# Layer-0 first-norm statistics and roots rescheduled across Pool, DVE and ACT, with the second batch's load issued earlier

A Trainium2 kernel in raw Bass, reviewed for correctness before it was run.

## The reference

~~~python
import numpy as np
import jax
import jax.numpy as jnp
def _softmax(x, axis=-1):
    return jax.nn.softmax(x, axis=axis)
def _gelu(x):
    return jax.nn.gelu(x, approximate=True)
def _silu(x):
    return jax.nn.silu(x)
def _sigmoid(x):
    return jax.nn.sigmoid(x)
def _layernorm(x, axis=-1, eps=1e-05):
    m = jnp.mean(x, axis=axis, keepdims=True)
    v = jnp.var(x, axis=axis, keepdims=True)
    return (x - m) / jnp.sqrt(v + eps)
def _scatter_add(tgt, idx, src, axis=0):
    return tgt.at[idx].add(src)
def _segment_sum(src, seg, n):
    return jax.ops.segment_sum(src, seg, n)
kernel_name = 'mk_adaln_d2_jaxref_r8_f9ac0c'
def setup_inputs(seed: int=0):
    np.random.seed(seed)
    _w = jnp.asarray
    def _L0_attn_setup():
        import jax, jax.numpy as jnp
        import numpy as np
        D_MODEL = 128
        D_K = 128
        LN_EPS = 1e-05
        key = jax.random.key(seed)
        k1, k2, k3 = jax.random.split(key, 3)
        B, N = (4, 1024)
        J = jax.random.normal(k1, (B, N, D_MODEL), dtype=jnp.float32)
        s = 1.0 / np.sqrt(D_MODEL)
        W_Q = jax.random.uniform(k2, (D_K, D_MODEL), jnp.float32, -s, s)
        W_K = jax.random.uniform(k3, (D_K, D_MODEL), jnp.float32, -s, s)
        gamma = jnp.ones((D_MODEL,), jnp.float32)
        beta = jnp.zeros((D_MODEL,), jnp.float32)
        return {'J': J, 'W_Q': W_Q, 'W_K': W_K, 'gamma': gamma, 'beta': beta}
    _L0_attn_in = _L0_attn_setup()
    def _L0_ffn_setup():
        import jax, jax.numpy as jnp
        import numpy as np
        NUM_EXPERTS = 8
        TOP_K = 2
        D = 128
        H = 4 * D
        B, S = (4, 256)
        key = jax.random.key(seed)
        ks = jax.random.split(key, 8)
        s = 0.02
        return {'x': jax.random.normal(ks[0], (B, S, D), dtype=jnp.float32), 'gate_w': jax.random.normal(ks[1], (NUM_EXPERTS, D), dtype=jnp.float32) * s, 'gate_b': jnp.zeros((NUM_EXPERTS,), dtype=jnp.float32), 'w1': jax.random.normal(ks[2], (NUM_EXPERTS, D, H), dtype=jnp.float32) * s, 'b1': jnp.zeros((NUM_EXPERTS, H), dtype=jnp.float32), 'w2': jax.random.normal(ks[3], (NUM_EXPERTS, H, D), dtype=jnp.float32) * s, 'b2': jnp.zeros((NUM_EXPERTS, D), dtype=jnp.float32)}
    _L0_ffn_in = _L0_ffn_setup()
    _L0_c = _w((lambda *s: np.random.randn(*s).astype(np.float32) * 0.05)(4, 128))
    _L0_wmod = _w((lambda *s: np.random.randn(*s).astype(np.float32) * 0.05)(128, 6 * 128) * 128 ** (-0.5))
    def _L1_attn_setup():
        import jax, jax.numpy as jnp
        import numpy as np
        HEADS = 16
        DIM_HEAD = 64
        ANCHORS = 64
        DIM = 128
        INNER = HEADS * DIM_HEAD
        SCALE = DIM_HEAD ** (-0.5)
        key = jax.random.key(seed)
        ks = jax.random.split(key, 5)
        b, n = (8, 512)
        x = jax.random.normal(ks[0], (b, n, DIM), dtype=jnp.float32)
        W_emb = jax.random.normal(ks[1], (2 * INNER, DIM), dtype=jnp.float32) * DIM ** (-0.5)
        W_anchor = jax.random.normal(ks[2], (ANCHORS, DIM_HEAD), dtype=jnp.float32) * DIM_HEAD ** (-0.5)
        W_out = jax.random.normal(ks[3], (DIM, INNER), dtype=jnp.float32) * INNER ** (-0.5)
        b_out = jnp.zeros((DIM,), dtype=jnp.float32)
        return {'x': x, 'W_emb': W_emb, 'W_anchor': W_anchor, 'W_out': W_out, 'b_out': b_out}
    _L1_attn_in = _L1_attn_setup()
    def _L1_ffn_setup():
        import jax, jax.numpy as jnp
        import numpy as np
        D_IN, D_HID = (128, 512)
        def _ternary(key, shape):
            return jax.random.randint(key, shape, -1, 2).astype(jnp.float32)
        def _tlin(x, w, s):
            return jnp.einsum('bsi,oi->bso', x, w) * s
        key = jax.random.key(seed)
        ks = jax.random.split(key, 12)
        inv = lambda fan: 1.0 / np.sqrt(fan).astype(np.float32)
        return {'x': jax.random.normal(ks[0], (4, 256, D_IN), dtype=jnp.float32), 'w1_w': _ternary(ks[1], (D_HID, D_IN)), 'w1_s': jax.random.uniform(ks[2], (D_HID,), dtype=jnp.float32) * inv(D_IN), 'w2_w': _ternary(ks[3], (D_HID, D_IN)), 'w2_s': jax.random.uniform(ks[4], (D_HID,), dtype=jnp.float32) * inv(D_IN), 'h1_w': _ternary(ks[5], (D_HID, D_HID)), 'h1_s': jax.random.uniform(ks[6], (D_HID,), dtype=jnp.float32) * inv(D_HID), 'h2_w': _ternary(ks[7], (D_HID, D_HID)), 'h2_s': jax.random.uniform(ks[8], (D_HID,), dtype=jnp.float32) * inv(D_HID), 'w3_w': _ternary(ks[9], (D_IN, D_HID)), 'w3_s': jax.random.uniform(ks[10], (D_IN,), dtype=jnp.float32) * inv(D_HID)}
    _L1_ffn_in = _L1_ffn_setup()
    _L1_c = _w((lambda *s: np.random.randn(*s).astype(np.float32) * 0.05)(4, 128))
    _L1_wmod = _w((lambda *s: np.random.randn(*s).astype(np.float32) * 0.05)(128, 6 * 128) * 128 ** (-0.5))
    _d = {'L0_attn_J': _L0_attn_in['J'], 'L0_attn_W_Q': _L0_attn_in['W_Q'], 'L0_attn_W_K': _L0_attn_in['W_K'], 'L0_attn_gamma': _L0_attn_in['gamma'], 'L0_attn_beta': _L0_attn_in['beta'], 'L0_ffn_gate_w': _L0_ffn_in['gate_w'], 'L0_ffn_gate_b': _L0_ffn_in['gate_b'], 'L0_ffn_w1': _L0_ffn_in['w1'], 'L0_ffn_b1': _L0_ffn_in['b1'], 'L0_ffn_w2': _L0_ffn_in['w2'], 'L0_ffn_b2': _L0_ffn_in['b2'], 'L0_c': _L0_c, 'L0_wmod': _L0_wmod, 'L1_attn_W_emb': _L1_attn_in['W_emb'], 'L1_attn_W_anchor': _L1_attn_in['W_anchor'], 'L1_attn_W_out': _L1_attn_in['W_out'], 'L1_attn_b_out': _L1_attn_in['b_out'], 'L1_ffn_w1_w': _L1_ffn_in['w1_w'], 'L1_ffn_w1_s': _L1_ffn_in['w1_s'], 'L1_ffn_w2_w': _L1_ffn_in['w2_w'], 'L1_ffn_w2_s': _L1_ffn_in['w2_s'], 'L1_ffn_h1_w': _L1_ffn_in['h1_w'], 'L1_ffn_h1_s': _L1_ffn_in['h1_s'], 'L1_ffn_h2_w': _L1_ffn_in['h2_w'], 'L1_ffn_h2_s': _L1_ffn_in['h2_s'], 'L1_ffn_w3_w': _L1_ffn_in['w3_w'], 'L1_ffn_w3_s': _L1_ffn_in['w3_s'], 'L1_c': _L1_c, 'L1_wmod': _L1_wmod}
    _x0 = _d['L0_attn_J']
    _d['L0_attn_J'] = jax.random.normal(jax.random.fold_in(jax.random.key(seed), 1), (4, 1024, 128), dtype=_x0.dtype)
    del _x0
    return _d
def reference(L0_attn_J, L0_attn_W_Q, L0_attn_W_K, L0_attn_gamma, L0_attn_beta, L0_ffn_gate_w, L0_ffn_gate_b, L0_ffn_w1, L0_ffn_b1, L0_ffn_w2, L0_ffn_b2, L0_c, L0_wmod, L1_attn_W_emb, L1_attn_W_anchor, L1_attn_W_out, L1_attn_b_out, L1_ffn_w1_w, L1_ffn_w1_s, L1_ffn_w2_w, L1_ffn_w2_s, L1_ffn_h1_w, L1_ffn_h1_s, L1_ffn_h2_w, L1_ffn_h2_s, L1_ffn_w3_w, L1_ffn_w3_s, L1_c, L1_wmod):
    def _L0_attn_ref(J, W_Q, W_K, gamma, beta):
        import jax, jax.numpy as jnp
        import numpy as np
        D_MODEL = 128
        D_K = 128
        LN_EPS = 1e-05
        Q = jnp.einsum('bnd,kd->bnk', J, W_Q)
        K = jnp.einsum('bnd,kd->bnk', J, W_K)
        M = jnp.einsum('bnk,bnd->bkd', K, J)
        J_new = jnp.einsum('bnk,bkd->bnd', Q, M) / jnp.sqrt(jnp.float32(D_K)) + J
        mu = jnp.mean(J_new, axis=-1, keepdims=True)
        var = jnp.mean(jnp.square(J_new - mu), axis=-1, keepdims=True)
        return (J_new - mu) * jax.lax.rsqrt(var + LN_EPS) * gamma + beta
    def _L0_ffn_ref(x, gate_w, gate_b, w1, b1, w2, b2):
        import jax, jax.numpy as jnp
        import numpy as np
        NUM_EXPERTS = 8
        TOP_K = 2
        D = 128
        H = 4 * D
        B, S = (4, 256)
        orig_shape = x.shape
        xf = x.reshape(-1, orig_shape[-1])
        gates = xf @ gate_w.T + gate_b
        weights, indices = jax.lax.top_k(gates, TOP_K)
        weights = jax.nn.softmax(weights, axis=-1)
        out = jnp.zeros_like(xf)
        for e in range(NUM_EXPERTS):
            w_e = jnp.sum(weights * (indices == e), axis=-1, keepdims=True)
            h = jax.nn.gelu(xf @ w1[e] + b1[e], approximate=False)
            out = out + w_e * (h @ w2[e] + b2[e])
        return out.reshape(orig_shape)
    def _L1_attn_ref(x, W_emb, W_anchor, W_out, b_out):
        import jax, jax.numpy as jnp
        import numpy as np
        HEADS = 16
        DIM_HEAD = 64
        ANCHORS = 64
        DIM = 128
        INNER = HEADS * DIM_HEAD
        SCALE = DIM_HEAD ** (-0.5)
        b, n, _ = x.shape
        emb = x @ W_emb.T
        qk, v = jnp.split(emb, 2, axis=-1)
        qk = qk.reshape(b, n, HEADS, DIM_HEAD).transpose(0, 2, 1, 3)
        v = v.reshape(b, n, HEADS, DIM_HEAD).transpose(0, 2, 1, 3)
        anchor_B = qk @ W_anchor.T * SCALE
        attn = jax.nn.softmax(anchor_B, axis=-1)
        s = jnp.sum(attn, axis=-2)
        recip = s ** (-1.0)
        recip = jnp.where(jnp.isinf(recip), 0.0, recip)
        out = jnp.einsum('bhna,bhnd->bhad', attn, v)
        out = recip[..., None] * out
        out = jnp.einsum('bhna,bhad->bhnd', attn, out)
        out = out.transpose(0, 2, 1, 3).reshape(b, n, INNER)
        return out @ W_out.T + b_out
    def _L1_ffn_ref(x, w1_w, w1_s, w2_w, w2_s, h1_w, h1_s, h2_w, h2_s, w3_w, w3_s):
        import jax, jax.numpy as jnp
        import numpy as np
        D_IN, D_HID = (128, 512)
        def _ternary(key, shape):
            return jax.random.randint(key, shape, -1, 2).astype(jnp.float32)
        def _tlin(x, w, s):
            return jnp.einsum('bsi,oi->bso', x, w) * s
        h = jax.nn.silu(_tlin(x, w1_w, w1_s)) * _tlin(x, w2_w, w2_s)
        h = jax.nn.gelu(_tlin(h, h1_w, h1_s), approximate=False)
        h = jax.nn.gelu(_tlin(h, h2_w, h2_s), approximate=False)
        return _tlin(h, w3_w, w3_s)
    x = L0_attn_J
    mod = (_silu(L0_c) @ L0_wmod).reshape(L0_c.shape[0], 6, 1, -1)
    sa, ca, ga, sb, cb, gb = (mod[:, 0], mod[:, 1], mod[:, 2], mod[:, 3], mod[:, 4], mod[:, 5])
    ga = (2 * (ga >= 0) - 1) * jnp.maximum(jnp.abs(ga), 0.25)
    gb = (2 * (gb >= 0) - 1) * jnp.maximum(jnp.abs(gb), 0.25)
    h = _layernorm(x, axis=-1) * (1 + ca) + sa
    x = x + ga * _L0_attn_ref(h, L0_attn_W_Q, L0_attn_W_K, L0_attn_gamma, L0_attn_beta)
    h = _layernorm(x, axis=-1) * (1 + cb) + sb
    x = x + gb * _L0_ffn_ref(h, L0_ffn_gate_w, L0_ffn_gate_b, L0_ffn_w1, L0_ffn_b1, L0_ffn_w2, L0_ffn_b2)
    mod = (_silu(L1_c) @ L1_wmod).reshape(L1_c.shape[0], 6, 1, -1)
    sa, ca, ga, sb, cb, gb = (mod[:, 0], mod[:, 1], mod[:, 2], mod[:, 3], mod[:, 4], mod[:, 5])
    ga = (2 * (ga >= 0) - 1) * jnp.maximum(jnp.abs(ga), 0.25)
    gb = (2 * (gb >= 0) - 1) * jnp.maximum(jnp.abs(gb), 0.25)
    h = _layernorm(x, axis=-1) * (1 + ca) + sa
    x = x + ga * _L1_attn_ref(h, L1_attn_W_emb, L1_attn_W_anchor, L1_attn_W_out, L1_attn_b_out)
    h = _layernorm(x, axis=-1) * (1 + cb) + sb
    x = x + gb * _L1_ffn_ref(h, L1_ffn_w1_w, L1_ffn_w1_s, L1_ffn_w2_w, L1_ffn_w2_s, L1_ffn_h1_w, L1_ffn_h1_s, L1_ffn_h2_w, L1_ffn_h2_s, L1_ffn_w3_w, L1_ffn_w3_s)
    return x
_drawn_inputs = setup_inputs
def setup_inputs(seed=0):
    import zlib
    import numpy as np
    out = dict(_drawn_inputs(seed))
    spreads = {'L0_attn_gamma': (1.0, 0.2),
     'L0_attn_beta': (0.0, 0.1),
     'L0_ffn_gate_b': (0.0, 0.1),
     'L0_ffn_b1': (0.0, 0.1),
     'L0_ffn_b2': (0.0, 0.1),
     'L1_attn_b_out': (0.0, 0.1)}
    factors = {}
    for name, (base, spread) in spreads.items():
        noise = np.random.default_rng([zlib.crc32(name.encode()), seed]).standard_normal(out[name].shape)
        drawn = base * np.exp(spread * noise) if base else spread * noise
        out[name] = jnp.asarray(drawn.astype(out[name].dtype))
    for name, factor in factors.items():
        out[name] = (out[name] * factor).astype(out[name].dtype)
    return out
~~~

## The kernel before

This version passed the check below.

Parts that the change does not touch are left out, as marked.

~~~python
import itertools
from contextlib import ExitStack
import concourse.bass as bass
from concourse import mybir
ALU = mybir.AluOpType
ACT = mybir.ActivationFunctionType
F32 = mybir.dt.float32
F32R = mybir.dt.float32r
I32 = mybir.dt.int32
U32 = mybir.dt.uint32
X = mybir.AxisListType.X
B, N, D = 4, 1024, 128
T = N // 128
G, GT = 2, 4
GW = GT * 128
E, HC = 8, 4
H, DH, A = 16, 64, 64
AC = H * A // 128
EPS = 1e-5
ACT_HI = (0, 2)
TOP_K = 2
REGION = B * N + GW
HW = GW // 2
WIDE, HALVES = B * N * TOP_K // GW, E - 1
NT = WIDE + HALVES
TILE_ORDER = [16, 0, 1, 17, 2, 3, 4, 18, 5, 6, 7, 19, 8, 9, 10, 20, 11, 12, 13, 21, 14, 15, 22]
DUMMY = E * REGION
LATE_LOADS = 10
REST_FROM = 4
NCOL = 9
C1A0, SA0, C1B0, SB0, GA1, GABO, C1B1, SB1, GBS3 = range(NCOL)
NROW = 5
R_GG, R_GBETA, R_GB0, R_C1A1, R_SA1 = range(NROW)
TINY = 2.938737e-39
TAKEN = -3.0e38
ROOT_BITS = 1597463007.0
PREP_STEPS, MAIN_STEPS = 12, 84
# ... lines 38 to 82 left out
def build(nc, ins, out):
    ctx = ExitStack()
    with ctx:
        def sb(name, shape, dt=F32):
            return ctx.enter_context(nc.sbuf_tensor(name, shape, dt))
        def sem(name):
            return ctx.enter_context(nc.semaphore(name))
# ... lines 90 to 135 left out
        LNS = ("L0a", "L0i", "L0b", "L1a", "L1b")
# ... lines 137 to 216 left out
        ps = ctx.enter_context(nc.psum_tensor("ps", [128, 8, 512], F32))
        scratch = nc.dram_tensor("rows_by_batch", (B, NROW * 128), F32, kind="Internal").ap()
        wsplit = nc.dram_tensor("w_split", (E, 128, 2048), F32, kind="Internal").ap()
        disp = nc.dram_tensor("rows_by_expert", (DUMMY + GW, 128), F32, kind="Internal").ap()
        ydisp = nc.dram_tensor("y_by_expert", ((2 * WIDE + HALVES) * HW, 128), F32, kind="Internal").ap()
        gs2, ts, cs, bs, tiles_ = range(G), range(T), range(HC), range(B), range(NT)
        bgs = [(b, g) for b in bs for g in gs2]
        l_mod, l_mod1, l_ln, l_small, l_rows, l_rows1, l_scr, l_ffn, l_emb, l_dummy, l_pad = (sem(n) for n in
            ("mod_loaded", "mod1_loaded", "gamma_beta_loaded", "small_loaded", "rows_loaded", "rows1_loaded", "rows_written",
             "ffn_loaded", "emb_loaded", "dummy_written", "pads_written"))
        l_x = [sem(f"x_loaded{b}") for b in bs]
        l_w = [sem(f"w_loaded{q}") for q in range(2)]
        w_stored = [sem(f"w_stored{q}") for q in range(2)]
        scattered = [sem(f"scattered{b}") for b in range(2)]
        u_pool, u_silu = sem("consts_made"), sem("silu_made")
        pe_setup = Once(sem("pe_setup"), ["cols0", "raw0", "raw1", "ww", "rows", "cols", "rest"])
        dve_setup = Once(sem("dve_setup"), ["modt0", "wwt", "consts", "rows1", "rows", "modt", "jv", "rest", "flag"])
        act_raw, pool_rows, pool_mod = Once(sem("act_raw"), range(2)), sem("pool_rows"), sem("pool_mod")
        pool_beta = sem("pool_beta")
# ... lines 236 to 239 left out
        pe_zT, pe_h0 = Once(sem("pe_zT"), bgs), Once(sem("pe_h0"), bgs)
        pe_gram, pe_P = Once(sem("pe_gram"), bs), Once(sem("pe_P"), bs)
        pe_raw, pe_jn = Once(sem("pe_raw"), bgs), Once(sem("pe_jn"), bgs)
        pe_zbT, pe_h1 = Once(sem("pe_zbT"), bgs), Once(sem("pe_h1"), bgs)
        pe_gate, pe_rank, pe_cnt = Once(sem("pe_gate"), bs), Once(sem("pe_rank"), bs), sem("pe_cnt")
        act_z, act_zb = Once(sem("act_z"), bgs[1:]), Once(sem("act_zb"), bgs[1:])
        dve_z = Once(sem("dve_z"), ["z", "zb"])
        act_h0T, act_h0 = Once(sem("act_h0T"), bgs), Once(sem("act_h0"), bgs)
        act_h1T, act_h1 = Once(sem("act_h1T"), bgs), Once(sem("act_h1"), bgs)
        act_gs, act_th = Once(sem("act_gs"), bs), Once(sem("act_th"), bs)
        dve_var = {k: Once(sem(f"dve_var_{k}"), bs) for k in ("L0a", "L0i", "L0b")}
        dve_nmr = {k: Once(sem(f"dve_nmr_{k}"), bs) for k in ("L0a", "L0b")}
        POOL_ROOTS = {"L0a": 3, "L0i": 2, "L0b": 1}
        pool_rs = {k: Once(sem(f"pool_rs_{k}"), range(n)) for k, n in POOL_ROOTS.items()}
        dve_pm, dve_pcat = Once(sem("dve_pm"), bs), Once(sem("dve_pcat"), bs)
        dve_x1 = Once(sem("dve_x1"), bgs)
        dve_gap, dve_sel, dve_w = (Once(sem(n), bs) for n in ("dve_gap", "dve_sel", "dve_w"))
        dve_rank, dve_pos = Once(sem("dve_rank"), bs), Once(sem("dve_pos"), bs)
        dve_tot, dve_meta, dve_ypos = Once(sem("dve_tot"), bs), sem("dve_meta"), sem("dve_ypos")
        jcs = [(j, c) for j in tiles_ for c in cs]
        m_w1 = [sem(f"m_w1_{s}") for s in range(3)]
        m_w2 = [sem(f"m_w2_{s}") for s in range(3)]
        m_x = [sem(f"m_x{s}") for s in range(3)]
        y_stored = [sem(f"y_stored{s}") for s in range(2)]
        mp_x, mp_f, mp_s, mp_y = (Once(sem(n), o) for n, o in
# ... lines 265 to 272 left out
        def loaded(sems, j):
            return sems[j % len(sems)], 16 * (j // len(sems) + 1)
        out_stored = [[sem(f"out_stored{i}{g}") for g in gs2] for i in range(2)]
        gathered = [sem(f"gathered{s}") for s in spans(0)]
        pe_res = Events(sem("pe_res"), [("A", 0), ("h3T", 0), ("A", 1), ("h3T", 1), ("F", 0), ("F", 1)])
        pe_h2T = Spans(sem("pe_h2T"))
        pe_logits = Events(sem("pe_logits"), ts)
        pe_maxT = Events(sem("pe_maxT"), ts)
        pe_shift = Events(sem("pe_shift"), ts)
        pe_z = Events(sem("pe_z"), ts)
        pe_attnT = Events(sem("pe_attnT"), [(t, h) for t in ts for h in range(2)])
        pe_fin = Events(sem("pe_fin"), ["s"] + [("C", j) for j in range(4)] + [("O", g) for g in gs2])
        def ffn_jobs(g, part):
# ... lines 286 to 292 left out
        act_hT = Spans(sem("act_hT"))
        act_maxT = Events(sem("act_maxT"), ts)
        act_exp = Events(sem("act_exp"), ts)
        act_attnT = Events(sem("act_attnT"), [(t, h) for t in ts for h in range(2)])
        act_zs = Events(sem("act_zs"), ["z"])
        act_y = Events(sem("act_y"), [("A", 0), ("A", 1), ("F", 0), ("F", 1)])
# ... lines 299 to 302 left out
        for k in ("L1a", "L1b"):
            for n, d in (("dve_var", var), ("dve_norm", norm), ("pool_rs", root)):
                ev = Events(sem(f"{n}_{k}"), gs2) if k == "L1b" else Spans(sem(f"{n}_{k}"))
                d[k] = ev
# ... lines 307 to 325 left out
        REST_PARTS = [(fab, 0), (fh1, 0), (fh1, 1024), (fh2, 0), (fh2, 1024), (fy, 0)]
        HT_BANKS = (6, 7, 0, 0)
        def hT_place(s, b):
            n = 128 * len(span(s, b))
            return (s, s, slice(0, n)) if b else (HT_BANKS[s], s // G, slice(s % G * n, (s % G + 1) * n))
        def all_gathered(s, b):
            return gathered[s], 16 * TOP_K * (len(span(s, 0)) + GT * b)
        sets = {(0, "ab"): 0, (0, "h1"): 1, (1, "ab"): 0, (0, "h2"): 2, (1, "h1"): 1, (1, "h2"): 0}
        set_free = {(0, "ab"): (pe_fin, ("O", 1)), (0, "h1"): (pe_fin, ("O", 1)),
# ... lines 335 to 337 left out
        FFN_BANKS = 6
# ... lines 339 to 348 left out
        GATES, RANKS, COUNTS = slice(0, T * E), slice(T * E, 2 * T * E), slice(2 * T * E, 2 * T * E + E)
# ... lines 350 to 354 left out
        def over_tiles(row, b, n):
            return rows[:, b, row, :].unsqueeze(1).broadcast_to([128, n, 128])
        block = ctx.enter_context(nc.Block())
        def by_tile(ap):
            return ap.rearrange("(p t) d -> p t d", t=T)
        @block.sync
        def _(sp):
            def load(dst, src, s):
                sp.dma_start(dst, src).then_inc(s, 16)
            for ev in every:
                if ev.credit():
                    sp.sem_inc(ev.sem, ev.credit())
            load(silu[:, :], ins["cT"], l_mod)
            load(xa[:, 0], by_tile(ins["x"][0]), l_x[0])
            load(wm[:, 0, :], ins["wmod"][:, 0:768], l_mod)
            load(wm[:, 1, :], ins["wmod"][:, 768:1536], l_mod1)
            load(gb_rows[0:B, 0, :], ins["gamma"].partition_broadcast(B), l_ln)
            load(gb_rows[0:B, 1, :], ins["beta"].partition_broadcast(B), l_ln)
            for dst, src in [(wkq[:, 0, :], ins["W_K"]), (wkq[:, 1, :], ins["W_Q"]), (gatew[:, :], ins["gate_w"]),
                             (bout[:, :], ins["b_out"]), (fs[:, :], ins["scales"]), (b1[:, :], ins["b1"]),
                             (b2[:, :], ins["b2"]), (gateb[:, :], ins["gate_b"].partition_broadcast(128))]:
                load(dst, src, l_small)
            for b in range(1, B):
                load(xa[:, b], by_tile(ins["x"][b]), l_x[b])
            def expert_weights(q):
                for i, w in enumerate(("w1", "w2")):
                    load(raw[q % 2][:, i].rearrange("p e n -> p (e n)"), ins[w][:, q * 1024:(q + 1) * 1024], l_w[q % 2])
            expert_weights(0)
            for i, s in enumerate((l_rows, l_rows1)):
                r = (slice(0, R_GB0), slice(R_GB0, NROW))[i]
                there = scratch.rearrange("b (r d) -> b r d", r=NROW)[:, r, :]
                sp.wait_ge(*(dve_setup.done("rows1") if i else (pool_rows, 1)))
                load(there, all_rows[0:B, r], l_scr)
                sp.wait_ge(l_scr, 16 * (i + 1))
                load(rows[:, :, r, :], there.partition_broadcast(128), s)
            expert_weights(1)
            sp.wait_ge(u_pool, 10)
            load(disp[DUMMY:DUMMY + GW, :].rearrange("(p i) d -> p i d", i=GT), zeros[:, :, :], l_dummy)
            for q in range(4):
                sp.wait_ge(*(w_lo if q else pool_lo).done((q, 1)))
                load(wsplit[2 * q:2 * q + 2].rearrange("e p n -> p e n"),
                     f(parts[q % 2][:, :, :, :, :]).rearrange("p e w s n -> p e (w s n)"), w_stored[q % 2])
                if q + 2 < 4:
                    expert_weights(q + 2)
                if q == 2:
                    sp.wait_ge(*second_use(w_stored, 2, 16))
                    load(ffn_raw[:, :], ins["ffn"], l_ffn)
            sp.wait_ge(dve_meta, 1)
            sp.nop(nofuse=True)
            row = sp.alloc_register("row")
            which = sp.alloc_register("which")
            for e in range(E):
                sp.reg_load(row, padrow[0:1, e:e + 1])
                load(disp[bass.ds(sp.snap(row), GW), :].rearrange("(p i) d -> p i d", i=GT), zeros[:, :, :], l_pad)
            def weights(j, i):
                sp.reg_load(which, expert[0:1, TILE_ORDER[j]:TILE_ORDER[j] + 1])
                load(f(wbuf[:, j % 3, i]).rearrange("p s n -> p (s n)"),
                     wsplit[bass.ds(sp.snap(which), 1), :, i * 1024:(i + 1) * 1024].rearrange("o p n -> p (o n)"),
                     (m_w1, m_w2)[i][j % 3])
            def tile_rows(j):
                n = width(j) // 128
                sp.reg_load(row, xbase[0:1, TILE_ORDER[j]:TILE_ORDER[j] + 1])
                load(xs[:, j % 3, 0:n], disp[bass.ds(sp.snap(row), n * 128), :].rearrange("(p i) d -> p i d", i=n),
                     m_x[j % 3])
            def store_y(j):
                sp.wait_ge(*md_y.done(j))
                n, at_ = width(j) // 128, first_row(j)
                load(ydisp[at_:at_ + n * 128, :].rearrange("(p i) d -> p i d", i=n), ysb[:, j % 2, 0:n], y_stored[j % 2])
            for q in (2, 3):
                sp.wait_ge(*second_use(w_stored, q, 16))
# ... lines 425 to 456 left out
            for b in bs:
                for g in gs2:
                    sp.wait_ge(*dve_res.now(("F", g), b))
                    load(by_tile(out[b])[:, g * GT:(g + 1) * GT, :], xb[:, b % 2, g * GT:(g + 1) * GT, :],
                         out_stored[b % 2][g])
            for i in range(2):
# ... lines 463 to 465 left out
        def _(pool):
# ... lines 467 to 482 left out
            gp.memset(zeros[:, :, :], 0.0).then_inc(u_pool, 1)
            def rstd(k, b):
                pool.wait_ge(*dve_var[k].done(b))
                gp.tensor_tensor(rs[k][:, b, :], ve[k][:, :], neghalf[:, :], ALU.pow)\
                    .then_inc(*pool_rs[k].raise_(b))
# ... lines 488 to 495 left out
            def settled(ins_):
                done[0] += 1
                ins_.then_inc(pool_mod, 1)
                pool.wait_ge(pool_mod, done[0])
            rstd("L0a", 0)
            pool.wait_ge(*act_raw.done(0))
            mj = mod[0:B, 0].rearrange("p (a j) d -> p j a d", a=2)
            w_, r_ = work[0:B], all_rows[0:B]
            settled(gp.tensor_scalar(w_[:, 0:2, :], mj[:, 2], 0.0, 2.0, ALU.is_ge, ALU.mult))
            settled(gp.tensor_scalar(w_[:, 0:2, :], w_[:, 0:2, :], -1.0, None, ALU.add))
            settled(gp.tensor_tensor(w_[:, 2:4, :], w_[:, 0:2, :], mj[:, 2], ALU.mult))
            settled(gp.tensor_scalar(w_[:, 2:4, :], w_[:, 2:4, :], 0.25, None, ALU.max))
            settled(gp.tensor_tensor(mj[:, 2], w_[:, 0:2, :], w_[:, 2:4, :], ALU.mult))
            pool.wait_ge(l_ln, 32)
            settled(gp.tensor_tensor(r_[:, R_GG, :], mod[0:B, 0, 2, :], gb_rows[0:B, 0, :], ALU.mult))
            gp.tensor_tensor(r_[:, R_GBETA, :], mod[0:B, 0, 2, :], gb_rows[0:B, 1, :], ALU.mult).then_inc(pool_rows, 1)
            rstd("L0a", 1)
            rstd("L0i", 0)
            pool.wait_ge(l_rows, 16)
            pool.wait_ge(*act_z.done((1, 1)))
            gp.tensor_tensor(xa[:, 1], xa[:, 1], over_tiles(R_GBETA, 1, T), ALU.add).then_inc(pool_beta, 1)
            rstd("L0b", 0)
            pool.wait_ge(*zb_done(0, 0))
            pool.wait_ge(*w_hi.done(0))
            for i in range(2):
                gp.tensor_tensor(parts[0][:, :, i, 1, :], raw[0][:, i], f(parts[0][:, :, i, 0, :]), ALU.subtract)\
                    .then_inc(*pool_lo.raise_((0, i)))
            rstd("L0a", 2)
            rstd("L0i", 1)
            for b in bs:
                scatter(b, ts)
            def gather(b, places):
                for t, k in places:
                    s = [s for s in spans(b) if t in span(s, b)][0]
                    if b and (t, k) == (s * GT, 0):
                        pool.wait_ge(*dve_comb.now(s if b > 1 else 2 * s + 1, b - 1))
                    gp.indirect_dma_start(yb[:, k, t, :], None, ydisp,
                                          bass.IndirectOffsetOnAxis(ypos[:, b, k, t:t + 1].bitcast(U32), 0))\
                        .then_inc(gathered[s], 16)
            def rstd1(k, g, b):
                t_ = span_at(g, b) if k == "L1a" else slice(g * GT, (g + 1) * GT)
                pool.wait_ge(*var[k].now(g, b))
                gp.tensor_tensor(rs[k][:, 0, t_], ve[k][:, t_], neghalf[:, t_], ALU.pow).then_inc(*root[k].raise_(g))
            def modulate(s, b):
                pool.wait_ge(*norm["L1a"].now(s, b))
                h, n = hn[:, span_at(s, b), :], len(span(s, b))
                gp.tensor_tensor(h, h, over_tiles(R_C1A1, b, n), ALU.mult).then_inc(*pool_mul.raise_(s))
                pool.wait_ge(*pool_mul.now(s, b))
# ... lines 544 to 549 left out
            pool.wait_ge(y_stored[1], 16 * (NT // 2))
            places = [(t, k) for t in ts for k in range(TOP_K)]
            gather(0, places[0:8])
            prepared(0, 0)
# ... lines 554 to 595 left out
        def _(act):
# ... lines 597 to 611 left out
            def normalize(k, src, dst, b, ev):
                act.wait_ge(*dve_nmr[k].done(b))
                for t in ts if b else range(GT, T):
                    last = sc.activation(dst[:, t, :], src[:, t, :], ACT.Identity, scale=rs[k][:, b, t:t + 1],
                                         bias=nmr[k][:, b, t:t + 1])
                    if t % GT == GT - 1:
                        last.then_inc(*ev.raise_((b, t // GT)))
            def z_made(b):
                if b >= 2:
                    act.wait_ge(*pe_zT.done((b - 2, 1)))
# ... lines 622 to 670 left out
                    h0T_out(b, g)
                for g in gs2:
                    h0_out(b, g)
                gram_out(b)
            raw_out(0)
            z_made(0)
            raw_out(1)
            act.wait_ge(*dve_setup.done("modt0"))
            first_half(0)
            expert_hi(0)
            z_made(1)
            first_half(1)
            act.wait_ge(*dve_setup.done("modt"))
            for b in bs:
                zb_made(b)
                for g in gs2:
                    h1T_out(b, g)
                for g in gs2:
                    h1_out(b, g)
                if b + 2 < B:
                    z_made(b + 2)
                tanh(b)
                if b + 2 < B:
                    first_half(b + 2)
                if b < B - 1:
                    expert_hi(b + 1)
            act.wait_ge(l_ffn, 16)
            for i, (w, at_, n) in enumerate(L1_PARTS):
                copy(w[:, 0, :], ffn_raw[:, at_:at_ + n]).then_inc(*f_hi.raise_(i))
            def x_hi(j):
                act.wait_ge(*mp_x.done(j))
                if j >= 2:
                    act.wait_ge(*mp_f.done((j - 2, HC - 1)))
# ... lines 704 to 872 left out
        def _(dve):
            v = nc.vector
            flat = "p a n -> p (a n)"
            first, second = [sem("dve_chain_a"), 0], [sem("dve_chain_b"), 0]
            chains = {"setup": first, "rows": first, "experts": first, **{b: second for b in bs}}
            def settle(own, ins_):
                chain = chains[own]
                chain[1] += 1
                ins_.then_inc(chain[0], 1)
                dve.wait_ge(chain[0], chain[1])
            def settle_alone(own, ins_):
                settle(own, ins_)
                v.memset(pad[:, :], 0.0)
            def tile_stats(own, srcs, to=stats):
                for i, s in enumerate(srcs):
                    last = v.bn_stats(to[:, i, :], s)
                settle_alone(own, last)
            def norm_stats(own, k, at_, srcs, to=stats):
                n = len(srcs)
                if to is stats:
                    tile_stats(own, srcs)
                for i in range(n):
                    last = v.bn_aggr(mv[k][:, at_ + i, :], to[:, i, :])
                settle(own, last)
                return v.tensor_scalar(ve[k][:, at_:at_ + n], mv[k][:, at_:at_ + n, 1], EPS, None, ALU.add)
            def split(own, dst_hi, dst_lo, src, ev, job):
                settle(own, v.tensor_copy(dst_hi, src))
                v.tensor_tensor(dst_lo, src, f(dst_hi), ALU.subtract).then_inc(*ev.raise_(job))
            def over_e(ap):
                return ap.unsqueeze(2).broadcast_to([128, T, E])
            def over_t(ap):
                return ap.unsqueeze(1).broadcast_to([128, T, E])
            def over_j(ap, n=E):
                return ap.unsqueeze(1).broadcast_to([128, NT, n])
            def inverse_root(k, b):
                own, y, v_ = "rows", rs[k][:, b, :], ve[k][:, :]
                dve.wait_ge(*dve_var[k].done(b))
                settle(own, v.tensor_scalar(y.bitcast(I32), v_.bitcast(I32), -0.5, ROOT_BITS, ALU.mult, ALU.add))
                for _ in range(3):
                    settle(own, v.tensor_tensor(newton[:, 0, :], y, v_, ALU.mult))
                    settle(own, v.scalar_tensor_tensor(newton[:, 1, :], newton[:, 0, :], -0.5, y, ALU.mult, ALU.mult))
                    settle(own, v.scalar_tensor_tensor(y, newton[:, 1, :], 1.5, y, ALU.add, ALU.mult))
            def norm_ready(k, b):
                if b >= POOL_ROOTS[k]:
                    inverse_root(k, b)
                minus_mean(k, b)
            def half_normalized(k, dst, job):
                for t in range(GT):
                    last = v.tensor_scalar(dst[:, 0, t, :], xa[:, 0, t, :], mv[k][:, t, 0:1], rs[k][:, 0, t:t + 1],
                                           ALU.subtract, ALU.mult)
                last.then_inc(*dve_z.raise_(job))
            def beta(b):
                dve.wait_ge(*act_z.done((b, 1)))
                if b == 0:
                    dve.wait_ge(*dve_z.done("z"))
                row = over_tiles(R_GBETA, b, T) if b else first_rows[:, 1, :].unsqueeze(1).broadcast_to([128, T, 128])
                settle("rows", v.tensor_tensor(xa[:, b], xa[:, b], row, ALU.add))
            def first_stats(b, to=stats):
                if to is stats:
                    dve.wait_ge(l_x[b], 16)
                norm_stats("rows", "L0a", 0, [xa[:, b, t, :] for t in ts], to).then_inc(*dve_var["L0a"].raise_(b))
            def minus_mean(k, b):
                if b < POOL_ROOTS[k]:
                    dve.wait_ge(*pool_rs[k].done(b))
                v.scalar_tensor_tensor(nmr[k][:, b, :], mv[k][:, :, 0], -1.0, rs[k][:, b, :], ALU.mult, ALU.mult)\
                    .then_inc(*dve_nmr[k].raise_(b))
            def centred(b):
                own = "rows"
                dve.wait_ge(*pe_P.done(b))
                if b >= 2:
                    dve.wait_ge(*pe_jn.done((b - 2, 1)))
                v.scalar_tensor_tensor(pm[:, b % 2, :], ps[:, 1, 128:256], D ** -0.5, ident[:, :], ALU.mult, ALU.add)\
                    .then_inc(*dve_pm.raise_(b))
# ... lines 946 to 950 left out
                v.scalar_tensor_tensor(pcat[:, b % 2, :], pm[:, b % 2, :], pmean[:, :],
                                       rows[:, b, R_GG, :] if b else first_rows[:, 0, :], ALU.add, ALU.mult)\
                    .then_inc(*dve_pcat.raise_(b))
            def jn(t, bank):
                return ps[:, bank + t // GT, (t % GT) * 128:(t % GT + 1) * 128]
            def inner_stats(b):
                for g in gs2:
                    dve.wait_ge(*pe_raw.done((b, g)))
                norm_stats("rows", "L0i", 0, [jn(t, 2) for t in ts]).then_inc(*dve_var["L0i"].raise_(b))
            def residual_1(b, halves=gs2):
                if b == 1 and 0 in halves:
                    dve.wait_ge(pool_beta, 1)
                if b < POOL_ROOTS["L0i"] and 0 in halves:
                    dve.wait_ge(*pool_rs["L0i"].done(b))
                for g in halves:
                    dve.wait_ge(*pe_jn.done((b, g)))
                    for t in range(g * GT, (g + 1) * GT):
                        last = v.scalar_tensor_tensor(xa[:, b, t, :], jn(t, 4), rs["L0i"][:, b, t:t + 1], xa[:, b, t, :],
                                                      ALU.mult, ALU.add)
                    last.then_inc(*dve_x1.raise_((b, g)))
                if 1 in halves:
                    dve.wait_ge(*dve_x1.done((b, 1)))
            def second_stats(b):
                v.memset(pad[:, :], 0.0)
                norm_stats("rows", "L0b", 0, [xa[:, b, t, :] for t in ts]).then_inc(*dve_var["L0b"].raise_(b))
            def choose(b):
                own = "rows"
                dve.wait_ge(*pe_gate.done(b))
                settle(own, v.tensor_tensor(gt[:, :, :], ps[:, 6, GATES].rearrange("p (t e) -> p t e", t=T),
# ... lines 980 to 1012 left out
            SIZE, START, SHIFT, WIDE_AT, HALF_AT, PAST = 0, 1, 2, 3, 4, 5
            wide, half = slice(0, E), slice(E, 2 * E)
            def plan_tiles():
# ... lines 1016 to 1046 left out
                settle(own, v.tensor_reduce(mten[:, 4, :], ended_at[:, :, :], X, ALU.add))
                settle(own, v.scalar_tensor_tensor(mten[:, 5, :], at_, float(GW), mten[:, 4, :], ALU.mult, ALU.add))
                settle(own, v.tensor_tensor(mten[:, 5, :], mten[:, 5, :], mten[:, 2, :], ALU.add))
                settle(own, v.tensor_tensor(mten[:, 3, :], which, mten[:, 3, :], ALU.subtract))
# ... lines 1051 to 1062 left out
            def y_positions():
                own = "rows"
                size, start, shift = mseg[:, SIZE, :], mseg[:, START, :], mseg[:, SHIFT, :]
                past, n = mseg[:, PAST, 0:1], B * TOP_K * T
# ... lines 1067 to 1077 left out
                settle(own, v.tensor_tensor(moved[:, :, :], moved[:, :, :], over_n(step), ALU.mult))
                settle(own, v.tensor_tensor(moved[:, :, :], moved[:, :, :], over_n(shift[:, wide]), ALU.subtract))
                settle(own, v.tensor_tensor(moved[:, :, :], moved[:, :, :],
                                            chosen[:, :, :, :, :].rearrange("p b k t e -> p (b k t) e"), ALU.mult))
                settle(own, v.tensor_reduce(movedf[:, :], moved[:, :, :], X, ALU.add))
                settle(own, v.tensor_tensor(movedf[:, :], movedf[:, :], posn, ALU.add))
                v.tensor_copy(ypos[:, :, :, :].rearrange("p b k t -> p (b k t)"), movedf[:, :]).then_inc(dve_ypos, 1)
            def remainders(q, i):
                dve.wait_ge(*w_hi.done(q))
                v.tensor_tensor(parts[q % 2][:, :, i, 1, :], raw[q % 2][:, i], f(parts[q % 2][:, :, i, 0, :]),
                                ALU.subtract).then_inc(*w_lo.raise_((q, i)))
            first_stats(0)
            dve.wait_ge(*pe_setup.done("cols0"))
            pt = ps[:, 1, 0:2 * B].rearrange("p (j b) -> p b j", b=B)
            v.tensor_scalar(modt[:, :, C1A0], pt[:, :, 0], 1.0, None, ALU.add)
            v.tensor_copy(modt[:, :, SA0], pt[:, :, 1]).then_inc(*dve_setup.raise_("modt0"))
            norm_ready("L0a", 0)
            half_normalized("L0a", z, "z")
            dve.wait_ge(*pe_setup.done("ww"))
            v.tensor_copy(wwt[:, :], ps[:, 6, 0:128]).then_inc(*dve_setup.raise_("wwt"))
            dve.wait_ge(u_pool, 9)
            v.tensor_copy(ltri[:, :], tri_f[:, :])
            v.tensor_copy(ones_r[:, :], ones_f[:, :]).then_inc(*dve_setup.raise_("consts"))
            first_stats(1)
            dve.wait_ge(*act_raw.done(1))
            mj = mod[0:B, 1].rearrange("p (a j) d -> p j a d", a=2)
            w_, r_ = work1[0:B], all_rows[0:B]
            v.tensor_scalar(mj[:, 1], mj[:, 1], 1.0, None, ALU.add)
            v.tensor_scalar(w_[:, 0:2, :], mj[:, 2], 0.0, 2.0, ALU.is_ge, ALU.mult)
            settle("setup", v.scalar_tensor_tensor(w_[:, 2:4, :], mj[:, 2], -1.0, mj[:, 2], ALU.mult, ALU.max))
            settle("setup", v.tensor_scalar(w_[:, 2:4, :], w_[:, 2:4, :], 0.25, None, ALU.max))
            settle("setup", v.scalar_tensor_tensor(mj[:, 2], w_[:, 0:2, :], -1.0, w_[:, 2:4, :], ALU.add, ALU.mult))
            v.tensor_copy(r_[:, R_C1A1, :], mod[0:B, 1, 1, :])
            v.tensor_copy(r_[:, R_SA1, :], mod[0:B, 1, 0, :])
            v.tensor_scalar(mod[0:B, 0, 4, :], mod[0:B, 0, 4, :], 1.0, None, ALU.add)
            dve.wait_ge(pool_rows, 1)
            v.tensor_copy(r_[:, R_GB0, :], mod[0:B, 0, 5, :]).then_inc(*dve_setup.raise_("rows1"))
            dve.wait_ge(*pe_setup.done("rows"))
            v.tensor_copy(first_rows[:, :, :].rearrange("p r d -> p (r d)"), ps[:, 6, 0:256])\
                .then_inc(*dve_setup.raise_("rows"))
            dve.wait_ge(*dve_setup.done("rows"))
            centred(0)
            norm_ready("L0a", 1)
            beta(0)
            inner_stats(0)
            dve.wait_ge(l_x[2], 16)
            tile_stats("rows", [xa[:, 2, t, :] for t in ts], next_stats)
            residual_1(0)
            second_stats(0)
            centred(1)
            dve.wait_ge(l_small, 8 * 16)
            dve.wait_ge(*pe_setup.done("cols"))
            pt = ps[:, 6, 0:6 * B].rearrange("p (j b) -> p b j", b=B)
            v.tensor_copy(modt[:, :, C1B0:GA1 + 1], pt[:, :, 0:3])
            v.tensor_scalar(modt[:, :, GABO], pt[:, :, 2], bout[:, :], None, ALU.mult)
            v.tensor_copy(modt[:, :, C1B1:SB1 + 1], pt[:, :, 3:5])
            v.tensor_scalar(modt[:, :, GBS3], pt[:, :, 5], fs[:, 4 * HC:4 * HC + 1], None, ALU.mult).then_inc(*dve_setup.raise_("modt"))
            settle("setup", v.tensor_copy(jv[:, :], ps[:, 6, 128:160]))
            norm_ready("L0b", 0)
            half_normalized("L0b", zb, "zb")
            v.tensor_scalar(order[:, :], jv[:, 0:E], -1.0, float(E), ALU.mult, ALU.add)
            v.tensor_scalar(erow[:, :], jv[:, 0:E], float(REGION), None, ALU.mult)
            v.tensor_scalar(tot[:, :], jv[:, 0:E], 0.0, None, ALU.mult).then_inc(*dve_setup.raise_("jv"))
            first_stats(2, next_stats)
            inner_stats(1)
            dve.wait_ge(*dve_setup.done("jv"))
            def both(q):
                for i in range(2):
                    remainders(q, i)
            norm_ready("L0a", 2)
            choose(0)
            residual_1(1, (0,))
            positions(0)
            residual_1(1, (1,))
            second_stats(1)
            norm_ready("L0b", 1)
            first_stats(3)
            inverse_root("L0a", 3)
            minus_mean("L0a", 3)
            v.tensor_scalar(thr[:, :], jv[:, 0:E], float(GW), None, ALU.mult)
            settle("setup", v.tensor_scalar(unit[:, :], jv[:, 0:NT], 0.5, WIDE / 2.0, ALU.mult, ALU.add))
            v.tensor_tensor(unit[:, :], unit[:, :], jv[:, 0:NT], ALU.min)
            settle("setup", v.tensor_tensor(upto[:, :, :], jv[:, 0:2 * E].unsqueeze(1).broadcast_to([128, 2 * E, 2 * E]),
                                            jv[:, 0:2 * E].unsqueeze(2).broadcast_to([128, 2 * E, 2 * E]), ALU.is_le))
            for b in range(1, B):
                totals(b - 1)
                weights(b - 1)
                if b + 1 < B:
                    centred(b + 1)
                    beta(b + 1)
                    inner_stats(b + 1)
                    inverse_root("L0i", b + 1)
                for q in ((), (1,), (2, 3))[b - 1]:
                    both(q)
# ... lines 1172 to 1175 left out
                if b + 1 < B:
                    second_stats(b + 1)
                    norm_ready("L0b", b + 1)
            totals(B - 1)
            weights(B - 1)
# ... lines 1181 to 1183 left out
            for i in range(4):
                w, at_, n = L1_PARTS[i]
                dve.wait_ge(*f_hi.done(i))
                v.tensor_tensor(w[:, 1, :], ffn_raw[:, at_:at_ + n], f(w[:, 0, :]), ALU.subtract).then_inc(f_lo, 1)
            def x_lo(j):
                dve.wait_ge(*ma_hi.done(j))
# ... lines 1190 to 1241 left out
            def stats_of(k, g, b):
                v.memset(pad[:, :], 0.0)
                ts_ = norm_tiles(k, g, b)
                norm_stats(b, k, ts_[0], [xb[:, b % 2, t, :] for t in ts_]).then_inc(*var[k].raise_(g))
            def normalized(k, g, b):
                dve.wait_ge(*root[k].now(g, b))
# ... lines 1248 to 1295 left out
            def hidden(g, part, b, midway=None):
# ... lines 1297 to 1306 left out
                for c in cs:
# ... lines 1308 to 1322 left out
                    else:
# ... lines 1324 to 1327 left out
                        if c == 1 and midway:
                            midway()
            dve.wait_ge(u_rest, len(REST_PARTS))
            v.tensor_reduce(rest[:, 0:1], rest[:, :], X, ALU.max).then_inc(*dve_setup.raise_("rest"))
            dve.wait_ge(*pe_setup.done("rest"))
# ... lines 1333 to 1420 left out
        def _(pe):
            te = nc.tensor
            def transposes(bank, srcs, rows_=128):
                for i, s in enumerate(srcs):
                    last_ = te.transpose(ps[0:rows_, bank, i * 128:(i + 1) * 128], s, ident[:, :])
# ... lines 1426 to 1467 left out
            def jn_raw(b):
                pe.wait_ge(*dve_pm.done(b))
                if b:
                    pe.wait_ge(*dve_var["L0i"].done(b - 1))
                for g in gs2:
                    rows_times(b, 2, pm[:, b % 2, :], g, pe_raw)
# ... lines 1474 to 1532 left out
            te.matmul(ps[:, 6, 0:256], ident[0:B, 0:1].broadcast_to([B, 128]),
                      all_rows[0:B, 0:2, :].rearrange("p r d -> p (r d)"), start=True, stop=True)\
                .then_inc(*pe_setup.raise_("rows"))
            product(0)
            jn_raw(0)
            jn_centred(0)
            for g in gs2:
                z_transposed(1, g)
            pe.wait_ge(*dve_setup.done("rows"))
            for j, (l, at_) in enumerate([(0, 4), (0, 3), (1, 2), (1, 4), (1, 3), (1, 5)]):
                te.transpose(ps[:, 6, j * B:(j + 1) * B], mod[0:B, l, at_, :], ident[0:B, 0:B])
# ... lines 1544 to 1625 left out
            def logits(t, b):
                pe.wait_ge(*dve_hTa.now(t // len(span(0, b)), b))
                pe.wait_ge(*(act_exp.now(t - 2, b) if t >= 2 else act_ffn.before((1, "h2", 2 * t + 1), b)))
                tok = slice((t % GT) * 128, (t % GT + 1) * 128)
# ... lines 1630 to 1819 left out
def kernel(**inputs):
# ... lines 1821 to 1852 left out
    aps = {k: nc.dram_tensor(f"in_{k}", a.shape, mybir.dt.from_np(a.dtype), kind="ExternalInput").ap()
           for k, a in arrays.items()}
    out = nc.dram_tensor("out_x", (B, N, D), F32, kind="ExternalOutput").ap()
# ... lines 1856 to 1859 left out
~~~

## The change

All four `L0a` inverse roots move to Pool, so DVE no longer runs its Newton chain for batch 3. The first-norm statistics are split into `first_stats` (the per-tile `bn_stats`) and `first_sums` (aggregation and variance), so DVE can do useful work while Pool computes a root. ACT normalizes batches 2 and 3 one step earlier, and SP loads `xa[:, 1]` before the second modulation weight so that `first_stats(1)` can start sooner.

~~~diff
--- before.py
+++ after.py
@@ -248,9 +248,9 @@
         act_h1T, act_h1 = Once(sem("act_h1T"), bgs), Once(sem("act_h1"), bgs)
         act_gs, act_th = Once(sem("act_gs"), bs), Once(sem("act_th"), bs)
         dve_var = {k: Once(sem(f"dve_var_{k}"), bs) for k in ("L0a", "L0i", "L0b")}
         dve_nmr = {k: Once(sem(f"dve_nmr_{k}"), bs) for k in ("L0a", "L0b")}
-        POOL_ROOTS = {"L0a": 3, "L0i": 2, "L0b": 1}
+        POOL_ROOTS = {"L0a": 4, "L0i": 2, "L0b": 1}
         pool_rs = {k: Once(sem(f"pool_rs_{k}"), range(n)) for k, n in POOL_ROOTS.items()}
         dve_pm, dve_pcat = Once(sem("dve_pm"), bs), Once(sem("dve_pcat"), bs)
         dve_x1 = Once(sem("dve_x1"), bgs)
         dve_gap, dve_sel, dve_w = (Once(sem(n), bs) for n in ("dve_gap", "dve_sel", "dve_w"))
@@ -366,16 +366,17 @@
                     sp.sem_inc(ev.sem, ev.credit())
             load(silu[:, :], ins["cT"], l_mod)
             load(xa[:, 0], by_tile(ins["x"][0]), l_x[0])
             load(wm[:, 0, :], ins["wmod"][:, 0:768], l_mod)
+            load(xa[:, 1], by_tile(ins["x"][1]), l_x[1])
             load(wm[:, 1, :], ins["wmod"][:, 768:1536], l_mod1)
             load(gb_rows[0:B, 0, :], ins["gamma"].partition_broadcast(B), l_ln)
             load(gb_rows[0:B, 1, :], ins["beta"].partition_broadcast(B), l_ln)
             for dst, src in [(wkq[:, 0, :], ins["W_K"]), (wkq[:, 1, :], ins["W_Q"]), (gatew[:, :], ins["gate_w"]),
                              (bout[:, :], ins["b_out"]), (fs[:, :], ins["scales"]), (b1[:, :], ins["b1"]),
                              (b2[:, :], ins["b2"]), (gateb[:, :], ins["gate_b"].partition_broadcast(128))]:
                 load(dst, src, l_small)
-            for b in range(1, B):
+            for b in range(2, B):
                 load(xa[:, b], by_tile(ins["x"][b]), l_x[b])
             def expert_weights(q):
                 for i, w in enumerate(("w1", "w2")):
                     load(raw[q % 2][:, i].rearrange("p e n -> p (e n)"), ins[w][:, q * 1024:(q + 1) * 1024], l_w[q % 2])
@@ -510,8 +511,9 @@
             settled(gp.tensor_tensor(r_[:, R_GG, :], mod[0:B, 0, 2, :], gb_rows[0:B, 0, :], ALU.mult))
             gp.tensor_tensor(r_[:, R_GBETA, :], mod[0:B, 0, 2, :], gb_rows[0:B, 1, :], ALU.mult).then_inc(pool_rows, 1)
             rstd("L0a", 1)
             rstd("L0i", 0)
+            rstd("L0a", 2)
             pool.wait_ge(l_rows, 16)
             pool.wait_ge(*act_z.done((1, 1)))
             gp.tensor_tensor(xa[:, 1], xa[:, 1], over_tiles(R_GBETA, 1, T), ALU.add).then_inc(pool_beta, 1)
             rstd("L0b", 0)
@@ -519,10 +521,10 @@
             pool.wait_ge(*w_hi.done(0))
             for i in range(2):
                 gp.tensor_tensor(parts[0][:, :, i, 1, :], raw[0][:, i], f(parts[0][:, :, i, 0, :]), ALU.subtract)\
                     .then_inc(*pool_lo.raise_((0, i)))
-            rstd("L0a", 2)
             rstd("L0i", 1)
+            rstd("L0a", 3)
             for b in bs:
                 scatter(b, ts)
             def gather(b, places):
                 for t, k in places:
@@ -679,17 +681,18 @@
             first_half(0)
             expert_hi(0)
             z_made(1)
             first_half(1)
+            z_made(2)
             act.wait_ge(*dve_setup.done("modt"))
             for b in bs:
                 zb_made(b)
                 for g in gs2:
                     h1T_out(b, g)
                 for g in gs2:
                     h1_out(b, g)
-                if b + 2 < B:
-                    z_made(b + 2)
+                if b == 0:
+                    z_made(3)
                 tanh(b)
                 if b + 2 < B:
                     first_half(b + 2)
                 if b < B - 1:
@@ -886,16 +889,16 @@
             def tile_stats(own, srcs, to=stats):
                 for i, s in enumerate(srcs):
                     last = v.bn_stats(to[:, i, :], s)
                 settle_alone(own, last)
-            def norm_stats(own, k, at_, srcs, to=stats):
-                n = len(srcs)
-                if to is stats:
-                    tile_stats(own, srcs)
+            def aggregated(own, k, at_, n, of=stats):
                 for i in range(n):
-                    last = v.bn_aggr(mv[k][:, at_ + i, :], to[:, i, :])
+                    last = v.bn_aggr(mv[k][:, at_ + i, :], of[:, i, :])
                 settle(own, last)
                 return v.tensor_scalar(ve[k][:, at_:at_ + n], mv[k][:, at_:at_ + n, 1], EPS, None, ALU.add)
+            def norm_stats(own, k, at_, srcs):
+                tile_stats(own, srcs)
+                return aggregated(own, k, at_, len(srcs))
             def split(own, dst_hi, dst_lo, src, ev, job):
                 settle(own, v.tensor_copy(dst_hi, src))
                 v.tensor_tensor(dst_lo, src, f(dst_hi), ALU.subtract).then_inc(*ev.raise_(job))
             def over_e(ap):
@@ -927,11 +930,12 @@
                     dve.wait_ge(*dve_z.done("z"))
                 row = over_tiles(R_GBETA, b, T) if b else first_rows[:, 1, :].unsqueeze(1).broadcast_to([128, T, 128])
                 settle("rows", v.tensor_tensor(xa[:, b], xa[:, b], row, ALU.add))
             def first_stats(b, to=stats):
-                if to is stats:
-                    dve.wait_ge(l_x[b], 16)
-                norm_stats("rows", "L0a", 0, [xa[:, b, t, :] for t in ts], to).then_inc(*dve_var["L0a"].raise_(b))
+                dve.wait_ge(l_x[b], 16)
+                tile_stats("rows", [xa[:, b, t, :] for t in ts], to)
+            def first_sums(b, of=stats):
+                aggregated("rows", "L0a", 0, T, of).then_inc(*dve_var["L0a"].raise_(b))
             def minus_mean(k, b):
                 if b < POOL_ROOTS[k]:
                     dve.wait_ge(*pool_rs[k].done(b))
                 v.scalar_tensor_tensor(nmr[k][:, b, :], mv[k][:, :, 0], -1.0, rs[k][:, b, :], ALU.mult, ALU.mult)\
@@ -1086,20 +1090,23 @@
                 dve.wait_ge(*w_hi.done(q))
                 v.tensor_tensor(parts[q % 2][:, :, i, 1, :], raw[q % 2][:, i], f(parts[q % 2][:, :, i, 0, :]),
                                 ALU.subtract).then_inc(*w_lo.raise_((q, i)))
             first_stats(0)
+            first_sums(0)
             dve.wait_ge(*pe_setup.done("cols0"))
             pt = ps[:, 1, 0:2 * B].rearrange("p (j b) -> p b j", b=B)
             v.tensor_scalar(modt[:, :, C1A0], pt[:, :, 0], 1.0, None, ALU.add)
             v.tensor_copy(modt[:, :, SA0], pt[:, :, 1]).then_inc(*dve_setup.raise_("modt0"))
+            first_stats(1)
             norm_ready("L0a", 0)
             half_normalized("L0a", z, "z")
             dve.wait_ge(*pe_setup.done("ww"))
             v.tensor_copy(wwt[:, :], ps[:, 6, 0:128]).then_inc(*dve_setup.raise_("wwt"))
             dve.wait_ge(u_pool, 9)
             v.tensor_copy(ltri[:, :], tri_f[:, :])
             v.tensor_copy(ones_r[:, :], ones_f[:, :]).then_inc(*dve_setup.raise_("consts"))
-            first_stats(1)
+            first_sums(1)
+            first_stats(2, next_stats)
             dve.wait_ge(*act_raw.done(1))
             mj = mod[0:B, 1].rearrange("p (a j) d -> p j a d", a=2)
             w_, r_ = work1[0:B], all_rows[0:B]
             v.tensor_scalar(mj[:, 1], mj[:, 1], 1.0, None, ALU.add)
@@ -1119,11 +1126,11 @@
             centred(0)
             norm_ready("L0a", 1)
             beta(0)
             inner_stats(0)
-            dve.wait_ge(l_x[2], 16)
-            tile_stats("rows", [xa[:, 2, t, :] for t in ts], next_stats)
+            first_sums(2, next_stats)
             residual_1(0)
+            minus_mean("L0a", 2)
             second_stats(0)
             centred(1)
             dve.wait_ge(l_small, 8 * 16)
             dve.wait_ge(*pe_setup.done("cols"))
@@ -1137,24 +1144,22 @@
             half_normalized("L0b", zb, "zb")
             v.tensor_scalar(order[:, :], jv[:, 0:E], -1.0, float(E), ALU.mult, ALU.add)
             v.tensor_scalar(erow[:, :], jv[:, 0:E], float(REGION), None, ALU.mult)
             v.tensor_scalar(tot[:, :], jv[:, 0:E], 0.0, None, ALU.mult).then_inc(*dve_setup.raise_("jv"))
-            first_stats(2, next_stats)
             inner_stats(1)
+            first_stats(3)
+            first_sums(3)
             dve.wait_ge(*dve_setup.done("jv"))
             def both(q):
                 for i in range(2):
                     remainders(q, i)
-            norm_ready("L0a", 2)
             choose(0)
+            minus_mean("L0a", 3)
             residual_1(1, (0,))
             positions(0)
             residual_1(1, (1,))
             second_stats(1)
             norm_ready("L0b", 1)
-            first_stats(3)
-            inverse_root("L0a", 3)
-            minus_mean("L0a", 3)
             v.tensor_scalar(thr[:, :], jv[:, 0:E], float(GW), None, ALU.mult)
             settle("setup", v.tensor_scalar(unit[:, :], jv[:, 0:NT], 0.5, WIDE / 2.0, ALU.mult, ALU.add))
             v.tensor_tensor(unit[:, :], unit[:, :], jv[:, 0:NT], ALU.min)
             settle("setup", v.tensor_tensor(upto[:, :, :], jv[:, 0:2 * E].unsqueeze(1).broadcast_to([128, 2 * E, 2 * E]),
~~~

## The check

The check is the build for the chip, then a run in the instruction-level simulator with its race detector on. The run must end, and the outputs must be finite and agree with the reference within bounds. The ways it can end:

A. it passes
B. a data race: two accesses to the same memory (SBUF, PSUM or DRAM) that nothing orders, a PSUM bank conflict among them
C. a semaphore race: a wait that different increments can meet, or an increment or clear that is not ordered with a wait and can change what the wait sees
D. deadlock or hang: instructions wait on each other for ever, whether the build finds the cycle, the simulator stops, or the run times out
E. NaN or inf turns up in an output or on the way
F. wrong values: finite, but they differ from the reference by more than the check allows
G. a read of memory that was never written or still holds another tile's data, or an access out of bounds
H. the build refuses the kernel: no space, an operand or instruction that the hardware rules do not allow, or a check of the builder such as low-precision accumulation
I. the chip stops the program with an error

## The review, before the run

**`ve["L0a"]`: one [128, T] buffer for all batches, written by DVE and read by Pool.** Each new write must follow Pool's previous read.
- `first_sums(1)` follows `norm_ready("L0a", 0)`, which waits for `pool_rs` 0.
- `first_sums(2)` follows `norm_ready("L0a", 1)`.
- `first_sums(3)` follows `minus_mean("L0a", 2)`. With `POOL_ROOTS["L0a"] = 4`, that call waits for `pool_rs` 2.
- All three are closed.

**`mv["L0a"]`: also shared by all batches, and touched only by DVE.**
- Sums 2 come after `minus_mean` 1 and the settled `beta(0)`. Sums 3 come after `minus_mean` 2 and the settles of `second_stats(0)`.
- `first_sums(1)` is weaker. `half_normalized("L0a", z, "z")` reads `mv`, and `bn_aggr` then overwrites it with only three copies between and no wait on DVE's own progress. Previously a settled `tile_stats` stood there.
- This is write-after-read on one in-order engine. The Trainium skill's VectorE page warns about same-engine read-after-write, which is not the case here. Probably safe.

**`stats` and `next_stats`.**
- `stats` holds batch 1 from `first_stats(1)` to `first_sums(1)`. Only the root consumers and copies run between, and none of them calls `tile_stats`.
- `next_stats` holds batch 2 across `inner_stats(0)`, which uses `stats`.
- `first_stats(3)` overwrites `stats` after the settled aggregation of `inner_stats(1)`.
- Every `bn_stats` to `bn_aggr` read-after-write is settled inside `tile_stats`.

**Semaphore counts.**
- `dve_var["L0a"]`, `pool_rs["L0a"]` and `dve_nmr["L0a"]` are each raised four times, in the order 0, 1, 2, 3.
- `act_z` still rises in `bgs[1:]` order, because `z_made` runs 0, 1, 2, 3.
- `l_x[1]` is loaded once, and the later loop now starts at 2.

**Deadlock, batch 2.**
- ACT's `z_made(2)` needs `minus_mean("L0a", 2)`, which follows `residual_1(0)`. DVE up to there needs `pe_jn` of batch 0, `act_raw` 1 and `act_z` (0,1). None lies behind `z_made(2)` on ACT.
- Pool reaches `rstd("L0a", 2)` after `rstd("L0i", 0)`. Its input comes from `first_sums(2)`, directly after `inner_stats(0)`.
- `modt` needs `centred(1)`, which depends on ACT's `first_half(1)`; that is issued before `z_made(2)`.

**Deadlock, batch 3.**
- `z_made(3)` now precedes `tanh(0)` and needs `minus_mean("L0a", 3)`, which follows `choose(0)`. This is sound provided `choose(0)` never waits for `act_th`. The separate `weights(b)` is the natural consumer of `act_th`.
- `choose(0)` waits for `pe_gate(0)`. That could not depend on ACT work after `tanh(0)` in the passing version either.
- Pool's `rstd("L0a", 3)` follows `zb_done(0,0)`, `w_hi` 0 and `dve_var["L0i"]` 1. All are produced before `choose(0)`.

**`z` and `xa` reuse.** `z_made` keeps its explicit `act.wait_ge(*pe_zT.done((b - 2, 1)))`. `beta(2)` and `beta(3)` wait for `act_z`, so `xa` is not overwritten under the normalization. Pool's update of `xa[:, 1]` follows `act_z` (1,1), hence also `first_stats(1)`.

**Least trusted place: the PSUM bank that PE's `z_transposed(2, g)` and `z_transposed(3, g)` write.**
- Earlier, `act_z` for batch b+2 was raised after `h1_out(b)`, so waiting on it also proved that ACT had drained the h1 rows of batch b.
- Now `act_z` (2,·) precedes `h1_out(0)` and `act_z` (3,·) precedes `h1_out(1)`. PE itself is not edited.
- If those transposes reuse the h1 bank without their own `act_h1` wait, this is a race. The body of `z_transposed` is not shown.
- The visible code states reuse explicitly, as in `centred` (`pe_jn.done((b - 2, 1))`) and `jn_raw` (`dve_var["L0i"].done(b - 1)`). That favours an explicit wait here.
- Other orderings once implied by `dve_nmr` survive: `first_half(3)` still follows `tanh(1)`, which should wait on `choose(1)`, after `residual_1(1)`.

**Numerics and builder.** Pool's `pow` with `neghalf` already served batches 0 to 2, and batch 3 uses the same instruction. `norm_stats` keeps its remaining callers' signature. No new allocation or semaphore is made.

Chances: A 63, B 25, C 2, D 5, E 1, F 2, G 1, H 1, I 0.

Forecast: A

## The result

The version failed with a data race.

~~~text
RaceCondition: Single-core race (core 0)
WRITE(mv_L0a) without proper synchronization with prior op READ(mv_L0a) which is DVE instruction #30, but this WRITE is only synchronized with DVE instructions through #28.
Prior Instruction I-3268 : DVE TensorScalarPtr wait:S[pool_rs_L0a]>=1 out=[dt.float32@nmr_L0a_set:[[32, 128], [1, 8]]] in=[dt.float32@mv_L0a_set:[[16, 128], [2, 8]], -1, dt.float32@rs_L0a_set:[[32, 128], [1, 8]]] op0=AluOpType.mult reverse0=False op1=AluOpType.mult reverse1=False apply_transpose=False is_tensor_scalar_addr=False is_scalar_tensor_tensor=True is_tensor_tensor_scan=False negate_second_output=False  update:S[dve_nmr_L0a]++1
Current Instruction I-3278 : DVE BNStatsAggregate out=[dt.float32@mv_L0a_set:[[16, 128], [1, 2]]] in=[dt.float32@stats_set:[[48, 128], [1, 6]]] 
  Fil
~~~

## The repair

A later version passed the same check. Against the failing version:

~~~diff
--- before.py
+++ after.py
@@ -928,18 +928,22 @@
                 dve.wait_ge(*act_z.done((b, 1)))
                 if b == 0:
                     dve.wait_ge(*dve_z.done("z"))
                 row = over_tiles(R_GBETA, b, T) if b else first_rows[:, 1, :].unsqueeze(1).broadcast_to([128, T, 128])
                 settle("rows", v.tensor_tensor(xa[:, b], xa[:, b], row, ALU.add))
             def first_stats(b, to=stats):
                 dve.wait_ge(l_x[b], 16)
                 tile_stats("rows", [xa[:, b, t, :] for t in ts], to)
             def first_sums(b, of=stats):
+                if b:
+                    dve.wait_ge(*dve_nmr["L0a"].done(b - 1))
+                if b == 1:
+                    dve.wait_ge(*z_done(0, 0))
                 aggregated("rows", "L0a", 0, T, of).then_inc(*dve_var["L0a"].raise_(b))
             def minus_mean(k, b):
                 if b < POOL_ROOTS[k]:
                     dve.wait_ge(*pool_rs[k].done(b))
                 v.scalar_tensor_tensor(nmr[k][:, b, :], mv[k][:, :, 0], -1.0, rs[k][:, b, :], ALU.mult, ALU.mult)\
                     .then_inc(*dve_nmr[k].raise_(b))
             def centred(b):
                 own = "rows"
                 dve.wait_ge(*pe_P.done(b))
~~~

## Why

The fault is on `mv["L0a"]`, one buffer shared by all batches. It comes from splitting `first_stats` and moving its first half upward.

Before the change, `first_stats(1)` stood after `half_normalized("L0a", z, "z")`. It ran `tile_stats`, whose `settle_alone` made DVE wait for its last `bn_stats`, and only then the `bn_aggr` writes to `mv`. That wait came after every batch 0 reader of `mv`. It was there for the statistics, but it also ordered the readers of `mv` before the next writes.

After the change the order is:

1. `first_stats(1)`, with the settle;
2. `norm_ready("L0a", 0)`, whose `minus_mean` reads `mv[k][:, :, 0]`;
3. `half_normalized`, which reads `mv[k][:, t, 0:1]` four times;
4. three copies;
5. `first_sums(1)`, whose `bn_aggr` writes `mv`.

The last wait of DVE on its own progress now lies before the readers. The waits in between, on `pool_rs`, `pe_setup` and `u_pool`, are raised by other engines. None of them shows that those reads finished.

The tool's numbers agree if only DVE's operations are counted, from 1 and without waits, with T = 1024 / 128 = 8:

| Operations | DVE # |
|---|---|
| `first_stats(0)`: eight `bn_stats` and the `pad` memset | 1–9 |
| `first_sums(0)`: eight `bn_aggr` and the `ve` operation | 10–18 |
| two `modt` operations | 19–20 |
| `first_stats(1)`: eight `bn_stats`, the last one settled | 21–28 |
| `pad` memset | 29 |
| `minus_mean("L0a", 0)` | 30 |

So "READ(mv_L0a) which is DVE instruction #30, but this WRITE is only synchronized with DVE instructions through #28" is this pair. The reader's output `nmr_L0a_set` confirms `minus_mean`, and its `wait:S[pool_rs_L0a]>=1` confirms batch 0. By the same count the reads in `half_normalized` are #31 to #34, equally unordered. The tool printed only the #30 pair.

**The repair.** It adds two waits in `first_sums`.
- `dve.wait_ge(*dve_nmr["L0a"].done(b - 1))` waits for the increment that the previous batch's `minus_mean` makes. For b = 1 that is #30, so it removes the reported pair.
- `dve.wait_ge(*z_done(0, 0))` for b = 1 is meant for the `half_normalized` reads. The body of `z_done` is not printed. By its name and use it should be the `dve_z` "z" increment, made by the last of those four operations.

On that reading of `z_done`, both waits are on increments made by the readers themselves, so this is a real ordering and not a silenced check. If `z_done(0, 0)` is that increment, it alone would cover #30 too, since a settle on a later DVE operation already covered earlier ones in the passing version. That smaller repair is not run.

For b = 2 and b = 3 the new wait repeats an order already present. `beta(0)` settles after `minus_mean` of batch 1, and `second_stats(0)` settles after `minus_mean("L0a", 2)`.

`POOL_ROOTS`, the moved `rstd` calls, the earlier load of `xa[:, 1]` and the `z_made` moves have no part in this race. The repair leaves them alone, and the repaired version passed.

The evidence does not settle whether the failing version's outputs would have been right, because the checker stopped it.

## On a chip

Probably only the checker objects, though no chip run is shown. The Trainium skill's PSUM page calls VectorE's queue strict FIFO, and its VectorE page reports stale data for a read just behind a write, removed by one intervening DVE operation. Here the write comes behind the read with several operations between, a case no skill page measures.

## The review in hindsight

The review found this overwrite, naming the reads in `half_normalized` where the tool printed the one in `minus_mean`: it wrote that `bn_aggr` overwrites `mv` "with only three copies between and no wait on DVE's own progress" and that "Previously a settled `tile_stats` stood there". It then closed the point with "This is write-after-read on one in-order engine" and "Probably safe", and forecast A. Its least trusted place was a PSUM bank, whose code the passing repair left as it was.

The assumption was that program order on one engine counts as ordering for this check. The check asks whether something orders two accesses, and the kernel's own code shows that DVE orders such pairs explicitly. In `beta`, batch 0 does `dve.wait_ge(*dve_z.done("z"))` before DVE overwrites `xa[:, 0]`, which DVE itself read in `half_normalized`. That is a same-engine write-after-read, guarded by a semaphore. Set beside it, an unguarded overwrite of `mv` after the same function's reads is the exception.

Counting to the last settle confirms the gap that the review had already seen: the last settle is on the eighth `bn_stats` of `first_stats(1)`, two DVE operations before `minus_mean`. The reasoning for batches 2 and 3, which named the settles, was sound.

## What to carry to other kernels

When a function that contains a wait is split or moved, list every buffer that the wait ordered, including ones it was not written for. For each shared buffer, find the engine's last wait on its own progress before the overwrite and check that the operation it waits for is the last reader or a later one. Under a race detector like this one, program order on DVE alone does not order a write after an earlier read. A wait on another engine's semaphore helps only if that increment itself depends on the reader or on a later operation of the reader's engine.
